# A change to a kernel

A Trainium2 kernel in raw Bass. Each change is traced through the code before it is run; then its result is given, and at the end why.

## The inputs

The reference program's inputs, by name, type and shape:

~~~text
x: float32 [4, 256, 256]
itok_BxS_13_99985: int32 [4, 256]
ctx_2048: float32 [4, 256, 256]
L0_attn_qkv: float32 [256, 768]
L0_attn_o_proj: float32 [256, 256]
L0_attn_gamma: float32 [256]
L0_attn_beta: float32 [256]
L0_ffn_gate_w: float32 [12, 256]
L0_ffn_w1: float32 [12, 160, 256]
L0_ffn_w2: float32 [12, 256, 160]
L0_ffn_w3: float32 [12, 160, 256]
~~~

## The kernel

This version passes the check below. Parts that the changes do not touch are left out, as marked.

~~~python
from contextlib import ExitStack
import numpy as np
import concourse.bass as bass
from concourse import mybir
F32 = mybir.dt.float32
BF16 = mybir.dt.bfloat16
I32 = mybir.dt.int32
U32 = mybir.dt.uint32
ALU = mybir.AluOpType
ACT = mybir.ActivationFunctionType
AX = mybir.AxisListType
# ... lines 12 to 17 stand in the diff
    NT = T // P
    B = ids.shape[0]
    TB = NT // B
    S = T // B
    E2 = ctx_t.shape[2]
    VOCAB = 12500
    PER_EXPERT = VOCAB // E2
    E3 = gate_t.shape[2]
# ... lines 26 to 34 stand in the diff
        def sb(name, shape, dt=F32):
# ... lines 36 to 42 stand in the diff
        bank = [stack.enter_context(nc.psum_tensor(f"bank{i}", [P, 512], F32)) for i in range(8)]
        ident = sb("ident", [P, P])
        ident_bf = sb("ident_bf", [P, P], BF16)
        causal_bf = sb("causal_bf", [P, S], BF16)
# ... lines 47 to 52 stand in the diff
        qkv_sb = sb("qkv_sb", [P, 3, KD, D])
        wo_sb = sb("wo_sb", [P, KD, D])
# ... lines 55 to 59 left out
        w13_sb = sb("w13_sb", [P, KD, E3, 2 * F3])
        w2a_sb = sb("w2a_sb", [P, E3, D])
        w2b_sb = sb("w2b_sb", [F3R, E3, D])
# ... lines 63 to 67 left out
        h2_sb = xn_sb
        x2_sb = x_sb
        h3_sb = h1_sb
# ... lines 71 to 73 left out
        NORMS = 4
        stats = sb("stats", [P, NORMS, NT, 6])
# ... lines 76 to 81 stand in the diff
        prob_sb = sb("prob_sb", [P, 2, TB, S])
        probT_sb = sb("probT_sb", [P, 2, 3, P])
        negmax = sb("negmax", [P, NT])
        rowsum = sb("rowsum", [P, NT])
        rowinv = sb("rowinv", [P, NT])
        class Routing:
            def __init__(self, tag, E, C, tiles):
                self.tag, self.E, self.C, self.tiles = tag, E, C, tiles
                self.expert = sb(f"{tag}_expert", [P, C])
                self.onehot = sb(f"{tag}_onehot", [P, E, C], BF16)
# ... lines 92 to 105 stand in the diff
                self.spare = sb(f"{tag}_spare", [P, tiles])
                self.unused = sb(f"{tag}_unused", [P, tiles])
                self.dest_f = sb(f"{tag}_dest_f", [P, tiles])
                self.dest = sb(f"{tag}_dest", [P, tiles], I32)
                self.src = sb(f"{tag}_src", [P, tiles], I32)
                self.past = sb(f"{tag}_past", [P, tiles, E])
                self.tile_f = sb(f"{tag}_tile_f", [P, tiles])
                self.tile_expert = sb(f"{tag}_tile_expert", [P, tiles], I32)
# ... lines 114 to 125 stand in the diff
        top_val = sb("top_val", [P, NT, 8])
        top_idx = sb("top_idx", [P, NT, 8], U32)
        gap = sb("gap", [P, NT])
        top_w = sb("top_w", [P, TOPK, NT])
        h3T_sb = sb("h3T_sb", [P, 2, KD, P])
        rows_in = sb("rows_in", [P, 4, D])
# ... lines 132 to 149 left out
        s_const = sem("s_const")
# ... lines 151 to 157 left out
        s_rstd = [sem(f"s_rstd{n}") for n in range(NORMS)]
        s_norm = [sem(f"s_norm{n}") for n in range(NORMS)]
# ... lines 160 to 169 left out
        s_probT = sem("s_probT")
        s_probT_sb = sem("s_probT_sb")
# ... lines 172 to 180 stand in the diff
        s_logit = sem("s_logit")
        s_max8 = sem("s_max8")
# ... lines 183 to 187 left out
        s_y3_in = [sem(f"s_y3_in{b}") for b in range(B)]
# ... lines 189 to 191 left out
        class ExpertBlock:
            def __init__(self, tag, routing, first_w, first_n, width, second_w, src, dst):
                self.routing, self.tiles = routing, routing.tiles
                self.first_w, self.first_n, self.width = first_w, first_n, width
                self.second_w, self.src, self.dst = second_w, src, dst
                self.s_in = [sem(f"{tag}_in{m}") for m in range(4)]
                self.s_rowsT = sem(f"{tag}_rowsT")
                self.s_rowsT_sb = sem(f"{tag}_rowsT_sb")
                self.s_first = sem(f"{tag}_first")
                self.s_silu = sem(f"{tag}_silu")
                self.s_prod = sem(f"{tag}_prod")
                self.s_prodT = sem(f"{tag}_prodT")
                self.s_prodT_sb = sem(f"{tag}_prodT_sb")
                self.s_rest_sb = sem(f"{tag}_rest_sb")
# ... lines 206 to 219 stand in the diff
            for i in range(FIRST):
# ... lines 221 to 228 stand in the diff
        @block.sync
        def _(sp):
            rows = x.rearrange("(c p) d -> p c d", p=P)
            for b in range(B):
                sp.dma_start(x_sb[:, b * TB:(b + 1) * TB, :], rows[:, b * TB:(b + 1) * TB, :]).then_inc(s_x[b], 16)
            sp.dma_start(ctx_sb[:, :, :, :], ctx_t).then_inc(s_ctx, 16)
            sp.dma_start(gate_sb[:, :, :], gate_t).then_inc(s_gate, 16)
# ... lines 236 to 254 stand in the diff
                    sp.dma_start(y3_sb[:, k, b * TB:(b + 1) * TB, :], y3_rows[:, k, b * TB:(b + 1) * TB, :]).then_inc(s_y3_in[b], 16)
            out_rows = out.rearrange("(c p) d -> p c d", p=P)
            for b in range(B):
                sp.wait_ge(s_sum, TB * (b + 1))
                sp.dma_start(out_rows[:, b * TB:(b + 1) * TB, :], out_sb[:, b * TB:(b + 1) * TB, :]).then_inc(s_out, 16)
            sp.wait_ge(s_out, 16 * B)
        @block.gpsimd
        def _(pool):
# ... lines 263 to 265 left out
            pool.affine_select(out=ident[:, :], in_=ident[:, :], compare_op=ALU.not_equal, fill=1.0, base=0,
                               pattern=[[-1, P]], channel_multiplier=1).then_inc(s_ident, 1)
# ... lines 268 to 271 left out
            pool.tensor_copy(ident_bf[:, :], ident[:, :]).then_inc(s_const, 1)
            pool.wait_ge(s_fill, 5)
            pool.affine_select(out=causal_bf[:, :], in_=causal_bf[:, :], compare_op=ALU.is_ge, fill=MASKED, base=S - P,
                               pattern=[[-1, S]], channel_multiplier=1).then_inc(s_const, 1)
            pool.affine_select(out=before_bf[:, :], in_=before_bf[:, :], compare_op=ALU.is_gt, fill=0.0, base=0,
                               pattern=[[1, P]], channel_multiplier=-1).then_inc(s_const, 1)
            pool.iota(iota_slot[:, :], pattern=[[1, P]], base=0, channel_multiplier=0,
                      allow_small_or_imprecise_dtypes=True).then_inc(s_const, 1)
            pool.iota(iota_part[:, :], pattern=[[0, 1]], base=0, channel_multiplier=1,
# ... lines 281 to 286 stand in the diff
            def inverse_root(n, b):
                pool.wait_ge(s_var[n], b + 1)
                pool.tensor_tensor(rstd[:, n, b * TB:(b + 1) * TB], vareps[:, n, b * TB:(b + 1) * TB], pow_half[:, :],
                                   ALU.pow).then_inc(s_rstd[n], 1)
            def residual(b):
# ... lines 292 to 303 stand in the diff
                    pool.wait_ge(blk.s_y, j + 1)
                    pool.indirect_dma_start(
# ... lines 306 to 313 stand in the diff
                        gather(j + 4)
                    if j >= LAG:
                        scatter(j - LAG)
# ... lines 317 to 323 left out
            residual(1)
            residual(2)
# ... lines 326 to 353 stand in the diff
                    dve.bn_stats(stats[:, n, t, :], src[:, t, :]).then_inc(s_stat[n], 1)
                for t in ts:
                    dve.wait_ge(s_stat[n], t + 1)
                    dve.bn_aggr(meanvar[:, n, t, :], stats[:, n, t, :]).then_inc(s_mv[n], 1)
                dve.wait_ge(s_mv[n], TB * (b + 1))
                dve.tensor_scalar(vareps[:, n, b * TB:(b + 1) * TB], meanvar[:, n, b * TB:(b + 1) * TB, 1], EPS, None,
                                  ALU.add).then_inc(s_var[n], 1)
            def normalise(n, dst, src, b):
                dve.wait_ge(s_rstd[n], b + 1)
                for t in range(b * TB, (b + 1) * TB):
                    dve.tensor_scalar(dst[:, t, :], src[:, t, :], meanvar[:, n, t, 0:1], rstd[:, n, t:t + 1],
                                      ALU.subtract, ALU.mult).then_inc(s_norm[n], 1)
# ... lines 366 to 387 left out
            def attention_out(b):
# ... lines 389 to 391 left out
                for i in range(TB):
                    t = b * TB + i
                    dve.scalar_tensor_tensor(out=x1_sb[:, t, :], in0=bank[6][:, i * D:(i + 1) * D],
                                             scalar=rowinv[:, t:t + 1], in1=xh_sb[:, t, :], op0=ALU.mult,
                                             op1=ALU.add).then_inc(s_x1, 1)
                dve.wait_ge(s_x1, TB * (b + 1))
# ... lines 398 to 413 stand in the diff
                def step(self, ins):
                    self.n += 1
                    ins.then_inc(self.R.s_step, 1)
                def join(self):
                    dve.wait_ge(self.R.s_step, self.n)
            def slot_onehot(R):
                E, C = R.E, R.C
# ... lines 421 to 423 left out
            def slot_ranks(R, done):
                own = Steps(R, done)
                step, join = own.step, own.join
                E, C, NTL = R.E, R.C, R.tiles
                dve.wait_ge(R.s_counts, 1)
                in_tile = R.psum[:, 0:E * C]
                totals = R.psum[:, 256:256 + E * C]
                flat = lambda a: a[:, :, :].rearrange("p e c -> p (e c)")
# ... lines 432 to 487 stand in the diff
                own = Steps(R, done)
                step, join = own.step, own.join
                dve.wait_ge(R.s_table, 1)
                step(dve.tensor_copy(R.table[:, :, :], R.psum_table))
                join()
                step(dve.scalar_tensor_tensor(out=R.dest_f[:, :], in0=R.table[:, 1, :], scalar=float(P),
                                              in1=R.table[:, 0, :], op0=ALU.mult, op1=ALU.add))
                step(dve.scalar_tensor_tensor(out=R.unused[:, :], in0=R.table[:, 2, :], scalar=0.0, in1=R.spare[:, :],
                                              op0=ALU.is_equal, op1=ALU.mult))
# ... lines 497 to 503 stand in the diff
                    def rows_transposed(j, mj):
                        dve.wait_ge(blk.s_rowsT, j + 1)
                        if known is None or known >= 1:
                            dve.wait_ge(blk.s_first, j - 1)
                        dve.tensor_copy(rowsT[:, mj % 2, :, :], bank[mj % 2][:, 0:D]).then_inc(blk.s_rowsT_sb, 1)
                    if known == 0:
                        dve.wait_ge(blk.s_rowsT, 1)
                        dve.tensor_copy(rowsT[:, 0, :, :], bank[0][:, 0:D]).then_inc(blk.s_rowsT_sb, 1)
                    if known is None or known + 1 < blk.tiles:
                        rows_transposed(i + 1, m + 1)
                    if blk is X3 and (known is None or 2 <= known):
                        dve.wait_ge(blk.s_prodT, i - 1)
                        if known is None or known >= 4:
                            dve.wait_ge(blk.s_second, i - 3)
                        dve.tensor_copy(prodT[0:F3R, m % 2, 1, :], bank[m % 2][0:F3R, D:D + P]).then_inc(blk.s_rest_sb, 1)
                    if known is None or known < blk.tiles:
                        dve.wait_ge(blk.s_silu, i + 1)
                        if known is None or known >= 2:
                            dve.wait_ge(blk.s_prodT, i - 1)
                        dve.tensor_tensor(prod_sb[:, m % 2, 0:blk.width], silu_sb[:, m % 2, 0:blk.width],
                                          bank[2 + m % 2][:, factor0:factor0 + blk.width], ALU.mult).then_inc(blk.s_prod, 1)
# ... lines 525 to 530 left out
            norm_a(2)
# ... lines 532 to 542 stand in the diff
                    norm_c(b + 2)
                prob_transposed(b)
                if b + 3 < B:
# ... lines 546 to 561 left out
            def second_residual(b):
                dve.wait_ge(s_y2_in[b], 16)
                dve.tensor_tensor(x2_sb[:, b * TB:(b + 1) * TB, :], x1_sb[:, b * TB:(b + 1) * TB, :],
                                  y2_sb[:, b * TB:(b + 1) * TB, :], ALU.add).then_inc(s_x2, 1)
                dve.wait_ge(s_x2, b + 1)
                moments(3, x2_sb, b)
            second_residual(0)
# ... lines 569 to 575 stand in the diff
            best_two(NT - 2)
            best_two(NT - 1)
# ... lines 578 to 586 stand in the diff
                dve.wait_ge(s_y3_in[b], 16 * TOPK)
                if b == 0:
                    dve.wait_ge(s_topw, TOPK)
                for t in ts:
                    dve.scalar_tensor_tensor(out=out_sb[:, t, :], in0=y3_sb[:, 0, t, :], scalar=top_w[:, 0, t:t + 1],
                                             in1=x2_sb[:, t, :], op0=ALU.mult, op1=ALU.add).then_inc(s_mix, 1)
                for t in ts:
                    dve.wait_ge(s_mix, t + 1)
                    dve.scalar_tensor_tensor(out=out_sb[:, t, :], in0=y3_sb[:, 1, t, :], scalar=top_w[:, 1, t:t + 1],
                                             in1=out_sb[:, t, :], op0=ALU.mult, op1=ALU.add).then_inc(s_sum, 1)
        @block.scalar
        def _(act):
# ... lines 599 to 605 left out
            def xn_transposed(b):
# ... lines 607 to 611 left out
                for k in range(KD):
                    act.activation(xnT_sb[:, b % 2, k, :], bank[0][:, k * S:(k + 1) * S], ACT.Identity,
                                   bias=gb_sb[:, 1, k:k + 1], scale=gb_sb[:, 0, k:k + 1]).then_inc(s_xnT_sb, 1)
# ... lines 615 to 645 left out
            def expert_scalar(blk):
                def step(i, m, q, known):
                    if known is None or known >= 2:
                        act.wait_ge(blk.s_prodT, i - 1)
                        if known is None or known >= 4:
                            act.wait_ge(blk.s_second, i - 3)
                        n = D if blk is X2 else P
                        act.activation(prodT[:, m % 2, 0:n // P, :], bank[4 + m % 2][:, 0:n], ACT.Copy).then_inc(blk.s_prodT_sb, 1)
                    if known is None or known < blk.tiles:
                        act.wait_ge(blk.s_first, i + 1)
                        if known is None or known >= 2:
                            act.wait_ge(blk.s_prod, i - 1)
                        act.activation(silu_sb[:, m % 2, 0:blk.width], bank[2 + m % 2][:, 0:blk.width], ACT.Silu).then_inc(blk.s_silu, 1)
                    if known is None or known >= 2:
                        act.wait_ge(blk.s_second, i - 1)
                        if known is None or known >= 6:
                            act.wait_ge(blk.s_done[(m + 2) % 4], (q - (1 if m < 2 else 0)) * 16)
                        act.activation(rows_out[:, (m + 2) % 4, :], bank[6 + m % 2][:, 0:D], ACT.Copy).then_inc(blk.s_y, 1)
# ... lines 664 to 669 stand in the diff
                act.activation(h3T_sb[:, t % 2, :, :], bank[t % 2][:, 0:D], ACT.Copy).then_inc(s_h3T_sb, 1)
            act.wait_ge(s_gap, 1)
            for k in range(TOPK):
                act.activation(top_w[:, k, :], gap[:, :], ACT.Sigmoid, scale=1.0 - 2.0 * k).then_inc(s_topw, 1)
            expert_scalar(X3)
        @block.tensor
        def _(pe):
            def product(dst, lhs, rhs, signal=None):
                for k, (a, c) in enumerate(zip(lhs, rhs)):
                    ins = pe.matmul(dst, a, c, start=(k == 0), stop=(k == len(lhs) - 1))
# ... lines 680 to 693 left out
            def transpose_xn(b):
# ... lines 695 to 699 left out
                for k in range(KD):
                    for i in range(TB):
                        ins = pe.transpose(bank[0][:, k * S + i * P:k * S + (i + 1) * P], cols(xn_sb[:, b * TB + i, :], k), ident[:, :])
# ... lines 703 to 722 left out
            def scores(b):
# ... lines 724 to 729 left out
                for i in range(TB):
# ... lines 731 to 733 left out
                    for k in range(KD):
                        ins = pe.matmul(dst[:, 0:n], cols(pT[:, k, :], i), xT[:, k, 0:n], start=False,
                                        stop=(k == KD - 1))
                    ins.then_inc(s_score, 1)
            def transpose_probs(b):
# ... lines 739 to 741 left out
                for n, (i, j) in enumerate(((0, 0), (1, 0), (1, 1))):
                    ins = pe.transpose(bank[5][:, n * P:(n + 1) * P], cols(prob_sb[:, b % 2, i, :], j), ident[:, :])
# ... lines 744 to 752 left out
            def slot_counts(R):
                pe.wait_ge(R.s_onehot, 1)
                flat = R.onehot[:, :, :].rearrange("p e c -> p (e c)")
                pe.matmul(R.psum[:, 0:R.E * R.C], before_bf[:, :], flat, start=True, stop=True)
# ... lines 757 to 771 stand in the diff
                        pe.wait_ge(blk.s_rowsT_sb, j - 1)
                    if blk is X3 and (known is None or known >= 4):
                        pe.wait_ge(blk.s_rest_sb, j - 3)
                    for k in range(KD):
# ... lines 776 to 781 stand in the diff
                        pe.wait_ge(blk.s_prod, i - 1)
                        if known is None or known >= 4:
                            pe.wait_ge(blk.s_prodT_sb, i - 3)
                            if blk is X3:
                                pe.wait_ge(blk.s_rest_sb, i - 3)
                        src, dst = prod_sb[:, m % 2], bank[4 + m % 2]
                        pe.transpose(dst[:, 0:P], src[:, 0:P], ident[:, :])
                        if blk is X2:
                            rest = dst[:, P:2 * P]
                        else:
                            rest = bank[m % 2][0:blk.width - P, D:D + P]
                            if known is None or known < blk.tiles:
                                pe.wait_ge(blk.s_rowsT_sb, i + 1)
                        pe.transpose(rest, src[:, P:blk.width], ident[:, :]).then_inc(blk.s_prodT, 1)
# ... lines 796 to 809 stand in the diff
                        if known is None or known >= 4:
                            pe.wait_ge(blk.s_y, i - 3)
# ... lines 812 to 818 stand in the diff
            value_output_weights()
# ... lines 820 to 822 left out
            pe.wait_ge(s_const, 3)
# ... lines 824 to 839 left out
            pe.wait_ge(R2.s_ready, 1)
            expert_tensor(X2)
            def gate(t):
# ... lines 843 to 846 left out
                    pe.wait_ge(s_idx8, t - 1)
# ... lines 848 to 854 stand in the diff
                    ins = pe.transpose(bank[t % 2][:, k * P:(k + 1) * P], cols(h3_sb[:, t, :], k), ident[:, :])
                ins.then_inc(s_h3T, 1)
# ... lines 857 to 863 left out
            pe.wait_ge(R3.s_ready, 1)
# ... lines 865 to 867 left out
def kernel(**inputs):
# ... lines 869 to 873 left out
    T, D = x.shape[0] * x.shape[1], x.shape[2]
    KD = D // P
    ctx, qkv, wo = a["ctx_2048"], a["L0_attn_qkv"], a["L0_attn_o_proj"]
    w1, w2, w3, gate = a["L0_ffn_w1"], a["L0_ffn_w2"], a["L0_ffn_w3"], a["L0_ffn_gate_w"]
    E2, E3 = ctx.shape[0], gate.shape[0]
# ... lines 879 to 900 left out
~~~

## The check

Each version is built for the chip and then run in the instruction-level simulator with its race detector on. The run must end, and the outputs must be finite and agree with the reference within bounds. A version can fail by a data race, a semaphore race, a deadlock, NaN or inf, wrong values, a read of memory that it has not written, or a refusal by the build. The simulator fills memory that was never written with NaN and refuses most reads of bytes that still belong to an earlier tile. The race detector takes semaphore waits and drains, with what follows from them, as order. Queue order serves between TensorE's matmuls and transposes, except in the row-tile case below; on another engine it does not order a compute instruction's write after an earlier compute instruction's read, whatever the distance. It also counts as data races, when nothing orders them, two engines on one PSUM bank and 32-partition quadrant, reads included; two matmuls from different row tiles of one tiling mode into one bank and quadrant; and two Pool instructions in which different Q7 cores both read or both write the same 16 partitions, the cores being counted from each operand's start partition. A wait on an engine's compute instruction covers its earlier compute instructions. Most reads of SBUF or PSUM bytes last written under another tensor's name are refused, padding included.

## Change 1, to the kernel above

~~~diff
--- before.py
+++ after.py
@@ -12,6 +12,7 @@
 P = 128
 EPS = 1e-5
 MASKED = -1e30
+ROUND = 1.5 * 2.0 ** 23
 def decoder_layer(nc, x, ids, ctx_t, qkv_t, wo, gamma_beta, gate_t, w13_t, w2_lo_t, w2_hi_t, out):
     T, D = x.shape
     KD = D // P
@@ -26,9 +27,12 @@
     TOPK = 2
     F3 = w13_t.shape[3] // 2
     F3R = F3 - P
-    NT2 = T // P + E2 - 1
+    HALVES = 2
+    BH = B // HALVES
+    NT2H = T // P // HALVES + E2 - 1
+    NT2 = HALVES * NT2H
     NT3 = TOPK * T // P + E3 - 1
-    LOOP = 4
+    LOOP = 8
     FIRST = 6
     assert KD == 2 and TB == 2 and D == 256 and P < F3 <= 2 * P
     with ExitStack() as stack:
@@ -36,7 +40,7 @@
             return stack.enter_context(nc.sbuf_tensor(name, shape, dt))
         def sem(name):
             return stack.enter_context(nc.semaphore(name))
-        h2_dram = nc.dram_tensor("h2_rows", [T, D], F32).ap()
+        h2_dram = [nc.dram_tensor(f"h2_rows{h}", [T // HALVES, D], F32).ap() for h in range(HALVES)]
         y2_dram = nc.dram_tensor("y2_rows", [T + NT2 * P, D], F32).ap()
         h3_dram = nc.dram_tensor("h3_rows", [T, D], F32).ap()
         y3_dram = nc.dram_tensor("y3_rows", [TOPK * T + NT3 * P, D], F32).ap()
@@ -47,6 +51,7 @@
         before_bf = sb("before_bf", [P, P], BF16)
         ones_bf = sb("ones_bf", [P, P], BF16)
         iota_slot = sb("iota_slot", [P, P])
+        iota_bf = sb("iota_bf", [P, P], BF16)
         iota_part = sb("iota_part", [P, 1])
         iota_col = sb("iota_col", [P, TOPK * NT])
         pow_half = sb("pow_half", [P, TB])
@@ -76,6 +81,7 @@
         meanvar = sb("meanvar", [P, NORMS, NT, 2])
         vareps = sb("vareps", [P, NORMS, NT])
         rstd = sb("rstd", [P, NORMS, NT])
+        shift = sb("shift", [P, B])
         xnT_sb = sb("xnT_sb", [P, 2, KD, S])
         pT_sb = sb("pT_sb", [P, 2, KD, S])
         vv_sb = sb("vv_sb", [P, 2, TB, D])
@@ -92,14 +98,15 @@
                 self.goes_on = sb(f"{tag}_goes_on", [P, E, C])
                 self.cum = sb(f"{tag}_cum", [P, E, C])
                 self.rank = sb(f"{tag}_rank", [P, E, C])
-                self.ntile_i = sb(f"{tag}_ntile_i", [P, E], I32)
+                self.ntile_x = sb(f"{tag}_ntile_x", [P, E])
                 self.ntile = sb(f"{tag}_ntile", [P, E])
-                self.ones = sb(f"{tag}_ones", [P, E])
+                self.carry = sb(f"{tag}_carry", [P, E])
                 self.end = sb(f"{tag}_end", [P, E])
                 self.start = sb(f"{tag}_start", [P, E])
                 self.slot = sb(f"{tag}_slot", [P, C])
-                self.slot_i = sb(f"{tag}_slot_i", [P, 3, C], I32)
-                self.slot_f = sb(f"{tag}_slot_f", [P, 2, C])
+                self.tile_x = sb(f"{tag}_tile_x", [P, C])
+                self.tile_of = sb(f"{tag}_tile_of", [P, C])
+                self.row_of = sb(f"{tag}_row_of", [P, C])
                 self.at_row = sb(f"{tag}_at_row", [P, C, P], BF16)
                 self.at_tile = sb(f"{tag}_at_tile", [P, C, 3, tiles], BF16)
                 self.table = sb(f"{tag}_table", [P, 3, tiles])
@@ -114,12 +121,19 @@
                 self.s_onehot = sem(f"{tag}_s_onehot")
                 self.s_counts = sem(f"{tag}_s_counts")
                 self.s_step = sem(f"{tag}_s_step")
+                self.s_init = sem(f"{tag}_s_init")
                 self.s_rows = sem(f"{tag}_s_rows")
                 self.s_table = sem(f"{tag}_s_table")
                 self.s_ready = sem(f"{tag}_s_ready")
-        R2 = Routing("r2", E2, NT, NT2)
+        R2 = Routing("r2", HALVES * E2, NT, NT2)
+        half_first = sb("half_first", [P, NT])
+        half_offset = sb("half_offset", [P, HALVES * E2])
+        half_counted = sb("half_counted", [P, NT2])
+        half_last = sb("half_last", [P, NT2])
+        ntile_offset = sb("ntile_offset", [P, HALVES * E2])
         R3 = Routing("r3", E3, TOPK * NT, NT3)
         R2.psum, R2.psum_table = bank[7], bank[7][:, 64:64 + 3 * NT2]
+        R2.rows, R3.rows = T // HALVES, T
         R3.psum, R3.psum_table = bank[4], bank[5][:, 0:3 * NT3]
         ids_sb = sb("ids_sb", [NT, P], I32)
         ids_f = sb("ids_f", [NT, P])
@@ -172,9 +186,11 @@
         s_inv = sem("s_inv")
         s_attn = sem("s_attn")
         s_x1 = sem("s_x1")
-        s_h2_out = sem("s_h2_out")
+        s_h2_out = [sem(f"s_h2_out{b}") for b in range(B)]
         s_y2_in = [sem(f"s_y2_in{b}") for b in range(B)]
         s_x2 = sem("s_x2")
+        s_shift = sem("s_shift")
+        s_norm3_act = sem("s_norm3_act")
         s_h3_out = sem("s_h3_out")
         s_h3T = sem("s_h3T")
         s_h3T_sb = sem("s_h3T_sb")
@@ -206,14 +222,14 @@
                 self.s_second = sem(f"{tag}_second")
                 self.s_y = sem(f"{tag}_y")
                 self.s_done = [sem(f"{tag}_done{m}") for m in range(4)]
-            def scattered(self, eng):
+            def scattered(self, eng, tiles):
                 for m in range(4):
-                    eng.wait_ge(self.s_done[m], 16 * len(range(m, self.tiles, 4)))
+                    eng.wait_ge(self.s_done[m], 16 * len(range(m, tiles, 4)))
         X2 = ExpertBlock("x2", R2, ctx_sb, D, D, [ctx_sb[:, k] for k in range(KD)], h2_dram, y2_dram)
-        X3 = ExpertBlock("x3", R3, w13_sb, 2 * F3, F3, [w2a_sb, w2b_sb], h3_dram, y3_dram)
-        def pipeline(eng, tiles, step):
+        X3 = ExpertBlock("x3", R3, w13_sb, 2 * F3, F3, [w2a_sb, w2b_sb], [h3_dram], y3_dram)
+        def pipeline(eng, tiles, step, turn=lambda: None):
             def at(i):
-                step(i, i % LOOP, i // LOOP, i)
+                step(i, i % 4, i // 4, i)
             turns = (tiles - 1 - FIRST) // LOOP
             if turns < 2:
                 turns = 0
@@ -221,8 +237,10 @@
                 at(i)
             if turns:
                 with eng.Fori(0, turns) as n:
+                    turn()
                     for u in range(FIRST, FIRST + LOOP):
-                        step(n * LOOP + u, u % LOOP, n + u // LOOP, None)
+                        step(n * LOOP + u, u % 4, n * (LOOP // 4) + u // 4, None)
+            turn()
             for i in range(FIRST + LOOP * turns, tiles + 2):
                 at(i)
         block = stack.enter_context(nc.Block())
@@ -236,19 +254,21 @@
             sp.dma_start(w13_sb[:, :, :, :], w13_t).then_inc(s_w13, 16)
             sp.dma_start(w2a_sb[:, :, :], w2_lo_t).then_inc(s_w2a, 16)
             sp.dma_start(w2b_sb[:, :, :], w2_hi_t).then_inc(s_w2b, 16)
-            h2_rows = h2_dram.rearrange("(c p) d -> p c d", p=P)
             h3_rows = h3_dram.rearrange("(c p) d -> p c d", p=P)
             for b in range(B):
                 sp.wait_ge(s_norm[2], TB * (b + 1))
-                sp.dma_start(h2_rows[:, b * TB:(b + 1) * TB, :], h2_sb[:, b * TB:(b + 1) * TB, :]).then_inc(s_h2_out, 16)
-            X2.scattered(sp)
+                h2_rows = h2_dram[b // BH].rearrange("(c p) d -> p c d", p=P)
+                sp.dma_start(h2_rows[:, b % BH * TB:(b % BH + 1) * TB, :], h2_sb[:, b * TB:(b + 1) * TB, :]).then_inc(s_h2_out[b], 16)
             y2_rows = y2_dram[0:T, :].rearrange("(c p) d -> p c d", p=P)
             for b in range(B):
+                if b % BH == 0:
+                    X2.scattered(sp, NT2H * (b // BH + 1))
                 sp.dma_start(y2_sb[:, b * TB:(b + 1) * TB, :], y2_rows[:, b * TB:(b + 1) * TB, :]).then_inc(s_y2_in[b], 16)
             for b in range(B):
-                sp.wait_ge(s_norm[3], TB * (b + 1))
+                sp.wait_ge(s_norm[3], b + 1)
+                sp.wait_ge(s_norm3_act, b + 1)
                 sp.dma_start(h3_rows[:, b * TB:(b + 1) * TB, :], h3_sb[:, b * TB:(b + 1) * TB, :]).then_inc(s_h3_out, 16)
-            X3.scattered(sp)
+            X3.scattered(sp, NT3)
             y3_rows = y3_dram[0:TOPK * T, :].rearrange("(k c p) d -> p k c d", k=TOPK, p=P)
             for b in range(B):
                 for k in range(TOPK):
@@ -281,6 +301,8 @@
                       allow_small_or_imprecise_dtypes=True).then_inc(s_const, 1)
             pool.iota(iota_col[:, :], pattern=[[1, TOPK * NT]], base=0, channel_multiplier=0,
                       allow_small_or_imprecise_dtypes=True).then_inc(s_const, 1)
+            pool.iota(iota_bf[:, :], pattern=[[1, P]], base=0, channel_multiplier=0,
+                      allow_small_or_imprecise_dtypes=True).then_inc(s_const, 1)
             for R in (R2, R3):
                 pool.iota(R.spare[:, :], pattern=[[P, R.tiles]], base=R.C * P, channel_multiplier=1,
                           allow_small_or_imprecise_dtypes=True).then_inc(s_const, 1)
@@ -292,12 +314,18 @@
                 pool.wait_ge(s_norm[0], TB * (b + 1))
                 pool.tensor_tensor(xh_sb[:, b * TB:(b + 1) * TB, :], x_sb[:, b * TB:(b + 1) * TB, :],
                                    h1_sb[:, b * TB:(b + 1) * TB, :], ALU.add).then_inc(s_xh, 1)
-            def route_by_slot(blk):
+            def half_ready(j):
+                if j % NT2H == 0:
+                    for b in range(BH):
+                        pool.wait_ge(s_h2_out[j // NT2H * BH + b], 16)
+            def route_by_slot(blk, start, ready=None):
                 def gather(j):
+                    if ready is not None:
+                        ready(j)
                     if j >= 4:
                         pool.wait_ge(blk.s_rowsT, j - 3)
                     pool.indirect_dma_start(
-                        out=rows_in[:, j % 4, :], out_offset=None, in_=blk.src,
+                        out=rows_in[:, j % 4, :], out_offset=None, in_=blk.src[j * len(blk.src) // blk.tiles],
                         in_offset=bass.IndirectOffsetOnAxis(ap=blk.routing.src[:, j:j + 1].bitcast(U32), axis=0),
                     ).then_inc(blk.s_in[j % 4], 16)
                 def scatter(j):
@@ -306,8 +334,10 @@
                         out=blk.dst, in_=rows_out[:, j % 4, :], in_offset=None,
                         out_offset=bass.IndirectOffsetOnAxis(ap=blk.routing.dest[:, j:j + 1].bitcast(U32), axis=0),
                     ).then_inc(blk.s_done[j % 4], 16)
-                for j in range(4):
-                    gather(j)
+                if start:
+                    for j in range(4):
+                        gather(j)
+                    return
                 LAG = 3
                 for j in range(blk.tiles + LAG):
                     if j + 4 < blk.tiles:
@@ -326,28 +356,38 @@
             for b in range(B):
                 if b + 3 < B:
                     inverse_root(0, b + 3)
+                if b == B - 1:
+                    pool.wait_ge(R2.s_ready, 1)
+                    route_by_slot(X2, True, half_ready)
                 inverse_root(2, b)
                 if b + 3 < B:
                     inverse_root(1, b + 3)
                     residual(b + 3)
-            pool.wait_ge(s_h2_out, 16 * B)
-            pool.wait_ge(R2.s_ready, 1)
-            route_by_slot(X2)
+            route_by_slot(X2, False, half_ready)
             for b in range(B):
                 inverse_root(3, b)
             pool.wait_ge(s_h3_out, 16 * B)
             pool.wait_ge(R3.s_ready, 1)
-            route_by_slot(X3)
+            route_by_slot(X3, True)
+            route_by_slot(X3, False)
         @block.vector
         def _(dve):
-            dve.memset(R2.ones[:, :], 1.0).then_inc(R2.s_step, 1)
-            dve.memset(R3.ones[:, :], 1.0).then_inc(R3.s_step, 1)
             for R in (R2, R3):
-                dve.memset(R.goes_on[:, :, :], 1.0).then_inc(R.s_step, 1)
-            dve.wait_ge(R2.s_step, 2)
-            dve.memset(R2.goes_on[:, :, 0:1], 0.0).then_inc(R2.s_step, 1)
-            dve.wait_ge(R3.s_step, 2)
-            dve.memset(R3.goes_on[:, :, 0:1], 0.0).then_inc(R3.s_step, 1)
+                dve.memset(R.carry[:, :], 1.0).then_inc(R.s_init, 1)
+                dve.memset(R.goes_on[:, :, :], 1.0).then_inc(R.s_init, 1)
+            dve.memset(half_first[:, :], 0.0).then_inc(R2.s_init, 1)
+            dve.memset(half_offset[:, :], 0.0).then_inc(R2.s_init, 1)
+            dve.memset(half_counted[:, :], 0.0).then_inc(R2.s_init, 1)
+            dve.memset(half_last[:, :], float(E2 - 1)).then_inc(R2.s_init, 1)
+            for R in (R2, R3):
+                dve.wait_ge(R.s_init, 2)
+                dve.memset(R.goes_on[:, :, 0:1], 0.0).then_inc(R.s_init, 1)
+            dve.wait_ge(R2.s_init, 6)
+            dve.memset(R2.carry[:, E2:E2 + 1], 0.0).then_inc(R2.s_init, 1)
+            dve.memset(half_first[:, NT // 2:NT], float(E2)).then_inc(R2.s_init, 1)
+            dve.memset(half_offset[:, E2:E2 + 1], float(NT2H)).then_inc(R2.s_init, 1)
+            dve.memset(half_counted[:, NT2H:NT2], float(E2)).then_inc(R2.s_init, 1)
+            dve.memset(half_last[:, NT2H:NT2], float(2 * E2 - 1)).then_inc(R2.s_init, 1)
             def moments(n, src, b):
                 ts = range(b * TB, (b + 1) * TB)
                 for t in ts:
@@ -398,16 +438,14 @@
                 moments(2, x1_sb, b)
             def token_experts():
                 dve.wait_ge(s_idsT, 1)
+                dve.wait_ge(R2.s_init, 12)
                 for e in range(1, E2):
-                    if e == 1:
-                        ins = dve.tensor_scalar(R2.expert[:, :], bank[7][:, 0:NT], float(PER_EXPERT), None, ALU.is_ge)
-                    else:
-                        dve.wait_ge(R2.s_step, 3 + e - 1)
-                        ins = dve.scalar_tensor_tensor(out=R2.expert[:, :], in0=bank[7][:, 0:NT],
-                                                       scalar=float(e * PER_EXPERT), in1=R2.expert[:, :],
-                                                       op0=ALU.is_ge, op1=ALU.add)
-                    ins.then_inc(R2.s_step, 1)
-                dve.wait_ge(R2.s_step, 3 + E2 - 1)
+                    if e > 1:
+                        dve.wait_ge(R2.s_step, e - 1)
+                    dve.scalar_tensor_tensor(out=R2.expert[:, :], in0=bank[7][:, 0:NT], scalar=float(e * PER_EXPERT),
+                                             in1=half_first[:, :] if e == 1 else R2.expert[:, :],
+                                             op0=ALU.is_ge, op1=ALU.add).then_inc(R2.s_step, 1)
+                dve.wait_ge(R2.s_step, E2 - 1)
             class Steps:
                 def __init__(self, R, done):
                     self.R, self.n = R, done
@@ -432,56 +470,60 @@
                 step(dve.tensor_tensor_scan(flat(R.cum), flat(R.goes_on), totals, 0.0, ALU.mult, ALU.add))
                 join()
                 step(dve.tensor_tensor(flat(R.rank), flat(R.cum), totals, ALU.subtract))
-                step(dve.tensor_scalar(R.ntile_i[:, :], R.cum[:, :, C - 1], float(P - 1), None, ALU.add))
+                step(dve.tensor_scalar(R.ntile_x[:, :], R.cum[:, :, C - 1], 1.0 / P, (P - 1) / (2.0 * P), ALU.mult, ALU.add))
                 join()
                 step(dve.tensor_tensor(flat(R.rank), flat(R.rank), in_tile, ALU.add))
-                step(dve.tensor_scalar(R.ntile_i[:, :], R.ntile_i[:, :], 7, None, ALU.arith_shift_right))
-                join()
-                step(dve.tensor_copy(R.ntile[:, :], R.ntile_i[:, :]))
-                join()
-                step(dve.tensor_tensor_scan(R.end[:, :], R.ones[:, :], R.ntile[:, :], 0.0, ALU.mult, ALU.add))
+                step(dve.tensor_scalar(R.ntile[:, :], R.ntile_x[:, :], ROUND, -ROUND, ALU.add, ALU.add))
+                join()
+                widths = R.ntile
+                if R is R2:
+                    widths = ntile_offset
+                    step(dve.tensor_tensor(widths[:, :], R.ntile[:, :], half_offset[:, :], ALU.add))
+                    join()
+                step(dve.tensor_tensor_scan(R.end[:, :], R.carry[:, :], widths[:, :], 0.0, ALU.mult, ALU.add))
                 join()
                 step(dve.tensor_tensor(R.start[:, :], R.end[:, :], R.ntile[:, :], ALU.subtract))
                 step(dve.tensor_tensor(R.past[:, :, :],
                                        iota_slot[:, 0:NTL].rearrange("p (j o) -> p j o", o=1).to_broadcast([P, NTL, E]),
                                        R.end[:, :].rearrange("p (o e) -> p o e", o=1).to_broadcast([P, NTL, E]), ALU.is_ge))
                 join()
-                step(dve.tensor_reduce(R.tile_f[:, :], R.past[:, :, :], AX.X, ALU.add))
                 step(dve.scalar_tensor_tensor(out=R.rank[:, :, :],
                                               in0=R.start[:, :].rearrange("p (e o) -> p e o", o=1).to_broadcast([P, E, C]),
                                               scalar=float(P), in1=R.rank[:, :, :], op0=ALU.mult, op1=ALU.add))
-                join()
-                step(dve.tensor_scalar(R.tile_expert[:, :], R.tile_f[:, :], float(E - 1), None, ALU.min))
+                step(dve.tensor_reduce(R.tile_f[:, :], R.past[:, :, :], AX.X, ALU.add))
+                join()
                 step(dve.tensor_tensor(R.rank[:, :, :], R.rank[:, :, :], R.onehot[:, :, :], ALU.mult))
-                join()
+                if R is R2:
+                    step(dve.tensor_tensor(R.tile_f[:, :], R.tile_f[:, :], half_last[:, :], ALU.min))
+                    join()
+                    step(dve.tensor_tensor(R.tile_expert[:, :], R.tile_f[:, :], half_counted[:, :], ALU.subtract))
+                else:
+                    step(dve.tensor_scalar(R.tile_expert[:, :], R.tile_f[:, :], float(E - 1), None, ALU.min))
+                    join()
                 step(dve.tensor_reduce(R.slot[:, :], R.rank[:, :, :].rearrange("p e c -> p c e"), AX.X, ALU.add))
                 join()
-                step(dve.tensor_copy(R.slot_i[:, 0, :], R.slot[:, :]))
-                join()
-                step(dve.tensor_scalar(R.slot_i[:, 1, :], R.slot_i[:, 0, :], P - 1, None, ALU.bitwise_and))
-                step(dve.tensor_scalar(R.slot_i[:, 2, :], R.slot_i[:, 0, :], 7, None, ALU.arith_shift_right))
-                join()
-                step(dve.tensor_copy(R.slot_f[:, :, :], R.slot_i[:, 1:3, :]))
+                step(dve.tensor_scalar(R.tile_x[:, :], R.slot[:, :], 1.0 / P, -(P - 1) / (2.0 * P), ALU.mult, ALU.add))
                 return own.n
             def slot_rows(R, done):
                 own = Steps(R, done)
                 step, join = own.step, own.join
                 C, NTL = R.C, R.tiles
                 join()
+                step(dve.tensor_scalar(R.tile_of[:, :], R.tile_x[:, :], ROUND, -ROUND, ALU.add, ALU.add))
+                join()
                 step(dve.tensor_tensor(R.at_tile[:, :, 2, :],
                                        iota_slot[:, 0:NTL].rearrange("p (o j) -> p o j", o=1).to_broadcast([P, C, NTL]),
-                                       R.slot_f[:, 1, :].rearrange("p (c o) -> p c o", o=1).to_broadcast([P, C, NTL]),
+                                       R.tile_of[:, :].rearrange("p (c o) -> p c o", o=1).to_broadcast([P, C, NTL]),
                                        ALU.is_equal))
+                step(dve.scalar_tensor_tensor(out=R.row_of[:, :], in0=R.tile_of[:, :], scalar=float(-P), in1=R.slot[:, :],
+                                              op0=ALU.mult, op1=ALU.add))
                 join()
                 step(dve.tensor_scalar(R.at_tile[:, :, 0, :], R.at_tile[:, :, 2, :], iota_part[:, 0:1], None, ALU.mult))
                 step(dve.tensor_tensor(R.at_tile[:, :, 1, :], R.at_tile[:, :, 2, :],
                                        iota_col[:, 0:C].rearrange("p (c o) -> p c o", o=1).to_broadcast([P, C, NTL]),
                                        ALU.mult))
-                for half in range(2):
-                    cs = slice(half * C // 2, (half + 1) * C // 2)
-                    dve.tensor_tensor(R.at_row[:, cs, :],
-                                      iota_slot[:, :].rearrange("p (o q) -> p o q", o=1).to_broadcast([P, C // 2, P]),
-                                      R.slot_f[:, 0, cs].rearrange("p (c o) -> p c o", o=1).to_broadcast([P, C // 2, P]),
+                for c in range(C):
+                    dve.tensor_scalar(R.at_row[:, c, :], iota_bf[:, :], R.row_of[:, c:c + 1], None,
                                       ALU.is_equal).then_inc(R.s_rows, 1)
                 return own.n
             def slot_tables(R, done):
@@ -497,7 +539,7 @@
                 join()
                 step(dve.tensor_tensor(R.dest[:, :], R.dest_f[:, :], R.unused[:, :], ALU.add))
                 join()
-                dve.tensor_scalar(R.src[:, :], R.dest[:, :], T - 1, None, ALU.bitwise_and).then_inc(R.s_ready, 1)
+                dve.tensor_scalar(R.src[:, :], R.dest[:, :], R.rows - 1, None, ALU.bitwise_and).then_inc(R.s_ready, 1)
             def expert_vector(blk):
                 factor0 = blk.first_n - blk.width
                 def step(i, m, q, known):
@@ -532,11 +574,11 @@
             norm_b(1)
             norm_c(0)
             token_experts()
-            dve.wait_ge(s_const, 8)
+            dve.wait_ge(s_const, 9)
             slot_onehot(R2)
             norm_b(2)
             norm_c(1)
-            n = slot_ranks(R2, 3 + E2 - 1)
+            n = slot_ranks(R2, E2 - 1)
             for b in range(B):
                 row_max(b)
                 if b + 2 < B:
@@ -569,7 +611,12 @@
             for b in range(B):
                 if b + 1 < B:
                     second_residual(b + 1)
-                normalise(3, h3_sb, x2_sb, b)
+                t = b * TB
+                dve.wait_ge(s_rstd[3], b + 1)
+                dve.scalar_tensor_tensor(out=shift[:, b:b + 1], in0=meanvar[:, 3, t + 1, 0:1], scalar=-1.0,
+                                         in1=rstd[:, 3, t + 1:t + 2], op0=ALU.mult, op1=ALU.mult).then_inc(s_shift, 1)
+                dve.tensor_scalar(h3_sb[:, t, :], x2_sb[:, t, :], meanvar[:, 3, t, 0:1], rstd[:, 3, t:t + 1],
+                                  ALU.subtract, ALU.mult).then_inc(s_norm[3], 1)
                 if b >= 1:
                     best_two(TB * b - 2)
                     best_two(TB * b - 1)
@@ -578,9 +625,10 @@
             dve.wait_ge(s_idx8, NT)
             dve.tensor_copy(R3.expert[:, :].rearrange("p (k t) -> p t k", k=TOPK), top_idx[:, :, 0:TOPK]).then_inc(R3.s_step, 1)
             dve.tensor_tensor(gap[:, :], top_val[:, :, 0], top_val[:, :, 1], ALU.subtract).then_inc(s_gap, 1)
-            dve.wait_ge(R3.s_step, 4)
+            dve.wait_ge(R3.s_init, 3)
+            dve.wait_ge(R3.s_step, 1)
             slot_onehot(R3)
-            slot_tables(R3, slot_rows(R3, slot_ranks(R3, 4)))
+            slot_tables(R3, slot_rows(R3, slot_ranks(R3, 1)))
             expert_vector(X3)
             for b in range(B):
                 ts = range(b * TB, (b + 1) * TB)
@@ -664,6 +712,11 @@
                 pipeline(act, blk.tiles, step)
             expert_scalar(X2)
             for t in range(NT):
+                if t % TB == 0:
+                    b = t // TB
+                    act.wait_ge(s_shift, b + 1)
+                    act.activation(h3_sb[:, t + 1, :], x2_sb[:, t + 1, :], ACT.Identity, bias=shift[:, b:b + 1],
+                                   scale=rstd[:, 3, t + 1:t + 2]).then_inc(s_norm3_act, 1)
                 act.wait_ge(s_h3T, t + 1)
                 if t >= 2:
                     act.wait_ge(s_logit, t - 1)
@@ -757,15 +810,15 @@
                 pe.matmul(R.psum[:, 256:256 + R.E * R.C], ones_bf[:, :], flat, start=True, stop=True).then_inc(R.s_counts, 1)
             def slot_table(R):
                 for c in range(R.C):
-                    if c % (R.C // 2) == 0:
-                        pe.wait_ge(R.s_rows, c // (R.C // 2) + 1)
+                    pe.wait_ge(R.s_rows, c + 1)
                     ins = pe.matmul(R.psum_table, R.at_row[:, c, :], R.at_tile[:, c, :, :].rearrange("p a j -> p (a j)"),
                                     start=(c == 0), stop=(c == R.C - 1))
                 ins.then_inc(R.s_table, 1)
             def expert_tensor(blk):
                 experts = blk.routing.tile_expert
+                loaded = {}
                 def load_expert(j):
-                    return pe.value_load(experts[0:1, bass.ds(j, 1)], min_val=0, max_val=blk.routing.E - 1)
+                    return pe.value_load(experts[0:1, bass.ds(j, 1)], min_val=0, max_val=blk.first_w.shape[2] - 1)
                 def rows_transpose(j, m, q, known):
                     pe.wait_ge(blk.s_in[m % 4], q * 16)
                     if known is None or known >= 2:
@@ -776,6 +829,10 @@
                         ins = pe.transpose(bank[m % 2][:, k * P:(k + 1) * P], cols(rows_in[:, m % 4, :], k), ident[:, :])
                     ins.then_inc(blk.s_rowsT, 1)
                 def step(i, m, q, known):
+                    if known is None or known < blk.tiles:
+                        loaded[2] = load_expert(i)
+                    if 0 not in loaded and (known is None or known >= 2):
+                        loaded[0] = load_expert(i - 2)
                     if known == 0:
                         rows_transpose(0, 0, 1, 0)
                     if known is None or known >= 2:
@@ -796,14 +853,14 @@
                     if known is None or known + 1 < blk.tiles:
                         rows_transpose(i + 1, (m + 1) % 4, q + (2 if m == 3 else 1), None if known is None else known + 1)
                     if known is None or known < blk.tiles:
-                        e = load_expert(i)
+                        e = loaded[2]
                         pe.wait_ge(blk.s_rowsT_sb, i + 1)
                         if known is None or known >= 2:
                             pe.wait_ge(blk.s_prod, i - 1)
                         product(bank[2 + m % 2][:, 0:blk.first_n], [rowsT[:, m % 2, k, :] for k in range(KD)],
                                 [blk.first_w[:, k, bass.ds(e, 1), :] for k in range(KD)], blk.s_first)
                     if known is None or known >= 2:
-                        e = load_expert(i - 2)
+                        e = loaded[0]
                         pe.wait_ge(blk.s_prodT_sb, i - 1)
                         if blk is X3:
                             pe.wait_ge(blk.s_rest_sb, i - 1)
@@ -812,7 +869,12 @@
                         rest = blk.width - P
                         product(bank[6 + m % 2][:, 0:D], [prodT[:, m % 2, 0, :], prodT[0:rest, m % 2, 1, :]],
                                 [blk.second_w[0][:, bass.ds(e, 1), :], blk.second_w[1][:, bass.ds(e, 1), :]], blk.s_second)
-                pipeline(pe, blk.tiles, step)
+                    fresh = {k - 1: v for k, v in loaded.items() if k > 0}
+                    loaded.clear()
+                    loaded.update(fresh)
+                def turn():
+                    loaded.clear()
+                pipeline(pe, blk.tiles, step, turn)
             transpose_xn(0)
             pe.wait_ge(s_idsf, 1)
             pe.transpose(bank[7][:, 0:NT], ids_f[:, :], ident[0:NT, 0:NT]).then_inc(s_idsT, 1)
@@ -848,7 +910,7 @@
                 product(bank[2 + t % 2][:, 0:E3], [h3T_sb[:, t % 2, k, :] for k in range(KD)],
                         [gate_sb[:, k, :] for k in range(KD)], s_logit)
             for t in range(NT):
-                pe.wait_ge(s_norm[3], t + 1)
+                pe.wait_ge(s_norm[3] if t % TB == 0 else s_norm3_act, t // TB + 1)
                 if t >= 2:
                     pe.wait_ge(s_h3T_sb, t - 1)
                 for k in range(KD):
~~~

### Trace

1. Hunks in order.
- Constants: `ROUND`, `HALVES = 2`, `BH`, `NT2H`, `NT2`, `LOOP = 8`.
- `h2_dram` becomes two DRAM tensors.
- New SBUF: `iota_bf`, `shift`, `half_*`, `ntile_offset`, Routing fields. R2 gets `E = 2*E2`.
- Semaphores: `s_init`, `s_h2_out[b]`, `s_shift`, `s_norm3_act`.
- `scattered` takes a tile count; `pipeline` takes `turn` and modulo 4.
- SP: h2 stores per half, y2 loads per half, h3 waits on two semaphores.
- Pool: one more iota, the first X2 gathers issued early.
- DVE: initial memsets, token experts, rank rounding, per-column `at_row`, `shift`.
- ACT normalises odd h3 tiles. PE waits per column, reuses expert loads and changes its norm3 wait.

2. Does `R2.s_init` reach 12, and does each wait cover the right memsets? carry 1, goes_on 2, half_first 3, half_offset 4, half_counted 5, half_last 6, goes_on zero 7, then five more make 12. The overwrite of `goes_on` waits for 2. The other five follow `dve.wait_ge(R2.s_init, 6)`, and the sixth increment is `half_last`, DVE being strict FIFO. R3 reaches 3, as waited. Every count matches.

3. `s_step` bases. R2 now holds only the E2-1 expert steps: e=1 has no wait, e=2 waits for 1, the end waits for E2-1, and `slot_ranks(R2, E2 - 1)` agrees. R3 has the one copy of `top_idx`, and 1 is passed on. `s_const`: ident_bf 1, causal 2, before 3, slot 4, part 5, col 6, iota_bf 7, spares 8 and 9. DVE waits for 9; PE's wait for 3 still means the first three.

4. Does the magic rounding equal the shifts? ntile: count 0 gives 0.496, so 0; 1 gives 0.504, so 1; 128 gives 1.496, so 1; 129 gives 1.504, so 2. Tile: slot 128k gives k-0.496, so k; 128k+127 gives k+0.496, so k. Steps of 1/256 are exact in fp32, and near 1.5*2^23 the spacing is 1. The Trainium skill states that VectorE computes in fp32 internally. `row_of = -128*tile_of + slot` lies in 0..127, and bf16 holds those integers exactly in `iota_bf`.

5. Do the halves separate? `half_first` adds E2 to the columns NT/2 and up. In the scan `carry[E2] = 0` drops the first half's sum, and `half_offset[E2] = NT2H` starts the second there. For j < NT2H every second-half end exceeds j; tile_f is at most E2, cut to E2-1, less 0. For j >= NT2H all first-half ends are at most NT2H, so E2 are counted; the cut to 2*E2-1, less E2, leaves 0..E2-1. `max_val=blk.first_w.shape[2] - 1` fits the `[:, k, e, :]` indexing. `start = end - ntile` stays right because `ntile`, not `widths`, is subtracted.

6. DVE hazards in the rank steps. `tile_f` is reduced, joined, cut in place, joined, subtracted. `rank*onehot` is issued before a join on either branch, and the slot reduce comes after it. `tile_x` is the last step, and `slot_rows` begins with `join()`. `tile_of` is joined before `at_tile[2]` and `row_of`; both are joined before `at_row`. PE waits for `s_rows` c+1, which also covers the earlier `at_tile` steps on DVE. The table in bank 7, from column 64 on, shares the bank with the count columns, but `in_tile` was read before `s_rows` rose.

7. Gather and source. `j * len(blk.src) // blk.tiles` is 2j // (2*NT2H): 0 up to NT2H-1, then 1. X3's list of one gives 0 throughout. `src = dest & (T/2-1)` is the row within the half, and padding also stays in that half, so first-half gathers never touch rows still being stored. `half_ready(0)` waits for the first BH stores, `half_ready(NT2H)` for the rest.

8. Can Pool's early wait deadlock? At b = B-1 Pool waits for `R2.s_ready` and first-half stores before `inverse_root(2, B-1)`. Those stores need `rstd` 2 only for b < BH, already issued. Whether DVE's `slot_tables(R2, ...)` comes before it needs the last `rstd[2]` lies in the left-out lines 546 to 561, and PE's table in 824 to 839. The printed lines show no cycle; this stays a residual risk.

9. Early gathers let PE begin X2 while DVE is still in attention: is a bank hit? Only `rows_transpose(0)` and `(1)`, banks 0 and 1, can run ahead. The first product waits for `s_rowsT_sb`, which DVE gives after all its attention work. Bank 0's reader, ACT's `xnT_sb` copy, feeds PE's own scores. Bank 1's attention readers are not printed. Banks 6 and 7 come after DVE's X2 work.

10. y2 loads of the first half run beside second-half scatters into the same `y2_dram`. Is `s_done[m]` sound at a partial count? ACT waits for tile j-4's `s_done` before refilling `rows_out`, and scatter j waits for that `s_y`, so scatters of one slot are serial. Real rows are disjoint: first-half destinations against second-half tokens, and spare rows at T and above, unique per tile. Scatters in flight together already share that tensor, separated only by rows, so the overlap is judged by row.

11. Pipeline with LOOP 8. u=6..13: i = 8n+u, i//4 = 2n+u//4, m = u%4; right. The last looped i is at most tiles-2. `loaded`: i=0 leaves {1:v0}; i=1 leaves {0:v0, 1:v1}; i=2 uses v0. After `turn()` at i=6, load(6) and load(4); at i=7, load(7) and load(5); at i=8 v6 is reused. After the loop `turn()` clears again, so no loop register leaks. At i=tiles, key 0 holds tiles-2, then tiles-1.

12. h3 split. `shift = -mean*rstd`, and ACT gives x*rstd+shift. ACT waits for `s_shift` b+1; DVE issued it after waiting for rstd and writing x2, so both are covered. PE waits for `s_norm[3]` at even t and `s_norm3_act` at odd t, each at b+1. Liveness at b=1: DVE signals shift 2 and norm 2 before `best_two(0)`; ACT at t=2 needs shift 2, h3T 3, logit 1; PE t=2 needs norm 2. No cycle. SP waits for both semaphores before storing.

13. Operands: fp32 [P,1] scalars against bf16 in `at_row`; ACT bias and scale are [P,1] APs in SBUF; no new Pool operand lies in PSUM. New buffers are small, and the space total cannot be formed.

14. Weighing: no fault is met in the printed lines. The riskiest new access is the first-half y2 load beside running scatters, closed by `X2.scattered(sp, NT2H * (b // BH + 1))` and the disjoint rows. Next come Pool's early `R2.s_ready` wait, whose DVE side is not shown, and bank 1. The forecast is a pass.

Verdict before the run: it passes the check (chance of passing: 77 in 100).

### Result

The version passed the check.

## Why change 1 passed

A near version failed with a data race:

~~~text
RaceCondition: Single-core race (core 0)
READ(h2_rows) without proper synchronization with prior op WRITE(h2_rows) that updates s_h2_out3 to 16, but this READ only waited on s_h2_out3 >= 0. Both are SDMA packets (numbered per (queue, engine) ring, over the whole run, in the order their producers registered them): prior is packets on HWDGE queue of SP (qSPDynamicHW) engines 0,1,2,3,4,5,6,7,8,9,10,11,12,13,14,15 (#12 on engine 0); current is packet #6 on SWDGE queue 0 (qPoolDynamic) engine 8: different DMA queues, and nothing but a waited semaphore orders packets across queues. Remedy: wait the earlier DMA's semaphore before issuing th [cut]
[cut]
~~~

From that version to this one (the hunks that bear on the fault; 2 others are left out):

~~~diff
--- before.py
+++ after.py
@@ -40,5 +41,5 @@
         def sem(name):
             return stack.enter_context(nc.semaphore(name))
-        h2_dram = nc.dram_tensor("h2_rows", [T, D], F32).ap()
+        h2_dram = [nc.dram_tensor(f"h2_rows{h}", [T // HALVES, D], F32).ap() for h in range(HALVES)]
         y2_dram = nc.dram_tensor("y2_rows", [T + NT2 * P, D], F32).ap()
         h3_dram = nc.dram_tensor("h3_rows", [T, D], F32).ap()
@@ -133,4 +134,5 @@
         R3 = Routing("r3", E3, TOPK * NT, NT3)
         R2.psum, R2.psum_table = bank[7], bank[7][:, 64:64 + 3 * NT2]
+        R2.rows, R3.rows = T // HALVES, T
         R3.psum, R3.psum_table = bank[4], bank[5][:, 0:3 * NT3]
         ids_sb = sb("ids_sb", [NT, P], I32)
@@ -225,5 +227,5 @@
                     eng.wait_ge(self.s_done[m], 16 * len(range(m, tiles, 4)))
         X2 = ExpertBlock("x2", R2, ctx_sb, D, D, [ctx_sb[:, k] for k in range(KD)], h2_dram, y2_dram)
-        X3 = ExpertBlock("x3", R3, w13_sb, 2 * F3, F3, [w2a_sb, w2b_sb], h3_dram, y3_dram)
+        X3 = ExpertBlock("x3", R3, w13_sb, 2 * F3, F3, [w2a_sb, w2b_sb], [h3_dram], y3_dram)
         def pipeline(eng, tiles, step, turn=lambda: None):
             def at(i):
@@ -315,6 +317,6 @@
             def half_ready(j):
                 if j % NT2H == 0:
-                    for b in range(B // HALVES):
-                        pool.wait_ge(s_h2_out[j // NT2H * (B // HALVES) + b], 16)
+                    for b in range(BH):
+                        pool.wait_ge(s_h2_out[j // NT2H * BH + b], 16)
             def route_by_slot(blk, start, ready=None):
                 def gather(j):
@@ -324,5 +326,5 @@
                         pool.wait_ge(blk.s_rowsT, j - 3)
                     pool.indirect_dma_start(
-                        out=rows_in[:, j % 4, :], out_offset=None, in_=blk.src,
+                        out=rows_in[:, j % 4, :], out_offset=None, in_=blk.src[j * len(blk.src) // blk.tiles],
                         in_offset=bass.IndirectOffsetOnAxis(ap=blk.routing.src[:, j:j + 1].bitcast(U32), axis=0),
                     ).then_inc(blk.s_in[j % 4], 16)
@@ -538,5 +540,5 @@
                 step(dve.tensor_tensor(R.dest[:, :], R.dest_f[:, :], R.unused[:, :], ALU.add))
                 join()
-                dve.tensor_scalar(R.src[:, :], R.dest[:, :], T - 1, None, ALU.bitwise_and).then_inc(R.s_ready, 1)
+                dve.tensor_scalar(R.src[:, :], R.dest[:, :], R.rows - 1, None, ALU.bitwise_and).then_inc(R.s_ready, 1)
             def expert_vector(blk):
                 factor0 = blk.first_n - blk.width
~~~

The riskiest change is the first-half gathers, issued while second-half h2 stores are still pending. `half_ready(0)` waits only for the first `BH` semaphores `s_h2_out[b]`. That suffices because `h2_dram` is now two tensors, each gather takes `blk.src[j * len(blk.src) // blk.tiles]`, and the row index is masked with `R.rows - 1`, where `R2.rows` is `T // HALVES`. So a tile j below `NT2H` can address only rows of the first tensor, padding rows included, and all stores into it have been waited for.

The near version had the same per-block waits, but one tensor `h2_rows`, `in_=blk.src` and the mask `T - 1`. Its message names a read of `h2_rows` by a Pool-queue DMA that waited on `s_h2_out3 >= 0` against an SP store that raises it to 16: a store not waited for. Block 3 belongs to the second half, since `half_ready(0)` waits for every first-half block. Whether the detector took the whole tensor as the indirect source or some padding index reached a late row is not shown; the new form removes both possibilities.

The rule, from the message and the DMA page: only a waited completion semaphore orders a Pool-queue DMA after an earlier SP-queue DMA.

On a chip. No chip run of this version is shown, and a pass in the simulator leaves that open.

The trace in hindsight. The forecast was right. Step 7 decided it: it found that source choice and mask keep first-half gathers off rows still being stored. Step 14 nevertheless ranked the y2 load first, although the near run broke at the h2 gather.

Step 5 holds as well: the scan multiplies by `carry`, so `carry[E2] = 0` does drop the first half's sum. Steps 2, 3, 4 and 11 recount correctly.

Step 10 closed on disjoint rows, an assumption about how the checker treats indirect writes to `y2_dram`; the pass settles that for the simulator. Steps 8 and 9 left the early `R2.s_ready` wait and bank 1 to left-out lines; the pass shows neither a deadlock nor a race there.

To carry over. When an indirect gather is moved ahead of part of the stores into its DRAM source, check that the source tensor and the index mask confine every index, padding included, to rows whose store semaphores the issuing queue has waited for.
